# A change to a kernel

A Trainium2 kernel in raw Bass. Each change is traced through the code before it is run; then its result is given, and at the end why.

## The inputs

The reference program's inputs, by name, type and shape:

~~~text
L0_attn_x: float32 [16, 256, 256]
L0_attn_nu_log: float32 [32]
L0_attn_theta_log: float32 [32]
L0_attn_B_re: float32 [32, 256]
L0_attn_B_im: float32 [32, 256]
L0_attn_C_re: float32 [256, 32]
L0_attn_C_im: float32 [256, 32]
L0_attn_D: float32 [256]
L0_ffn_proj1: float32 [1024, 256]
L0_ffn_proj1_bias: float32 [1024]
L0_ffn_proj2: float32 [256, 1024]
L0_ffn_proj2_bias: float32 [256]
L0_ffn_gate_w: float32 [256, 8]
L1_attn_Wq: float32 [256, 3072]
L1_attn_Wkv_a: float32 [256, 128]
L1_attn_kv_norm_w: float32 [64]
L1_attn_Wkv_b: float32 [64, 4096]
L1_attn_Wo: float32 [2048, 256]
L1_ffn_base_w: float32 [256, 256]
L1_ffn_base_b: float32 [256]
L1_ffn_router_w: float32 [8, 256]
L1_ffn_router_b: float32 [8]
L1_ffn_lora_A: float32 [8, 256, 16]
L1_ffn_lora_B: float32 [8, 16, 256]
~~~

## The kernel

This version passes the check below. Parts that the changes do not touch are left out, as marked.

~~~python
import math
from contextlib import ExitStack
import numpy as np
import concourse.bass as bass
from concourse import mybir
F32 = mybir.dt.float32
F32R = mybir.dt.float32r
I32 = mybir.dt.int32
ALU = mybir.AluOpType
ACT = mybir.ActivationFunctionType
AX = mybir.AxisListType
NB = 16
T = 256
D = 256
NH = 16
NT = NB * T // 128
NC = NB // 2
LN_EPS = 1e-5
RMS_EPS = 1.1920928955078125e-07
SCALE = 1.0 / float(np.sqrt(192))
# ... lines 21 to 32 left out
EARLY = 224
# ... lines 34 to 38 left out
LAST_Q_AT = {2: (1, 2), 3: (3, 0), 6: (5, 7), 7: (6,), 9: (4,)}
Q0_AT = {}
LAST_LORA, LAST_SUM, LAST_SPREAD = 152, 153, 149
# ... lines 42 to 51 stand in the diff
    *[f"x{c}" for c in range(NC)], "x0b", "ident", "const", "nuth", *[f"wu{i}" for i in range(4)], "b1",
    "wd0", "wd1", "bt", "ct", "vec", "wqr",
    "wn0", "wn1", "wm", "wo0", "wo1", "tr", "out0", "out1", "c0", "c1",
    *[f"d{i}" for i in range(3)],
    "tx", "f1", "f2", "bu", "y", "wn_t", "wo_t", "ty", "mi_t", "tk", "tm", "q", "lo", "s", "pv", "o",
# ... lines 57 to 65 stand in the diff
        self.e = e
        self.sems = sems
        self.reached = {}
    def wait_ge(self, name, value):
        if value > self.reached.get(name, 0):
            self.e.wait_ge(self.sems[name], value)
            self.reached[name] = value
# ... lines 73 to 82 left out
def tiles(n):
    kind = unit(n)[1]
    if kind == "T":
        at = [(q, EARLY * e + 64 * q) for e in range(2) for q in range(3)]
    else:
        at = [(6, 0), (7, 256)] if kind == "W" else [(3, 0), (4, 128), (5, 320)]
# ... lines 89 to 134 left out
def build(nc, x, consts, rows, vecs, w1t, w2t, b1c, bt, ct, nuth, wqn, wkbt, wqr, wkva, wvbt, wo,
          baset, lorab, loraa, routert, out):
    ctx = ExitStack()
    with ctx:
        SEM = {name: ctx.enter_context(nc.semaphore(name)) for name in SEMAPHORES}
        def sb(name, shape, dt=F32, where=ctx):
            return where.enter_context(nc.sbuf_tensor(name, shape, dt))
        X = sb("X", [128, NT, D])
# ... lines 143 to 152 left out
        wq_hi = sb("wq_hi", [128, 2, NH // 2, 256], F32R)
# ... lines 154 to 159 left out
        st1 = sb("st1", [128, 4, 6])
        mv1 = sb("mv1", [128, 4, 2])
        rs1 = sb("rs1", [128, 6, 4])
        ri1 = sb("ri1", [128, 4], I32)
        l0 = ExitStack()
        stage = [sb(f"stage{i}", [128, 2048], F32, l0) for i in range(3)]
        stk = sb("stk", [128, 2, 512], F32, l0)
# ... lines 167 to 188 left out
        xn = [sb(f"xn{i}", [128, 4, D], F32, l0) for i in range(3)]
        z0 = sb("z0", [128, 4, D], F32, l0)
        th0 = sb("th0", [128, 4, D], F32, l0)
        par = sb("par", [128, 64], F32, l0)
        pari = sb("pari", [128, 4], I32, l0)
        trig = sb("trig", [128, 16, 16], F32, l0)
        st0 = sb("st0", [128, 4, 6], F32, l0)
        mv0 = sb("mv0", [128, 4, 2], F32, l0)
        rs0 = sb("rs0", [128, 5, 4], F32, l0)
        ri0 = sb("ri0", [128, 4], I32, l0)
# ... lines 199 to 203 left out
        yn = [sb(f"yn{i}", [128, 2, D], F32, l1) for i in range(2)]
        ML = sb("ML", [128, 2, 264], F32, l1)
# ... lines 206 to 209 left out
        kr = sb("kr", [128, 4, 2, 32], F32, l1)
# ... lines 211 to 233 left out
        z1 = spare[2]
# ... lines 235 to 238 left out
        tbank, fbank, obank, ubank, wbank = bank[0], (bank[1], bank[2]), (bank[4], bank[3], bank[6]), bank[5], bank[7]
# ... lines 240 to 252 left out
        def freed_by(kind, i):
# ... lines 254 to 260 left out
            return {"o": [("ob", i + 1)], "ty": [("yth", i + 1), ("ytl", i + 1)], "mi": [("mi", i + 1)],
                    "tk": [("kt", i + 1)], "tm": [("mt", i + 1), ("mtl", i + 1)], "lo": [("z1", i + 1)]}[kind]
        st3 = stage[0][:, :].rearrange("p (k n) -> p k n", k=2)
        st8 = stage[1][:, :].rearrange("p (k n) -> p k n", k=8)
        wrs = stage[2][:, :].rearrange("p (k q n) -> p k q n", k=2, q=NH // 2)
        wms = stage[2][:, 0:1040].rearrange("p (k n) -> p k n", k=2)
        lbs = stage[2][:, 1040:1296]
        bts = stk[:, 0, 0:256].rearrange("p (k n) -> p k n", k=2)
# ... lines 269 to 274 stand in the diff
            return par[:, i:i + n]
        def latent_pair(b, qt, pair):
            at = ring[jplace[("v", 4 * b + 2 * pair)] % RING]
            return PS[:, at:at + 2, :].rearrange("p i (u t) -> p i u t", u=2)[:, :, :, 128 * qt:128 * qt + 128]
        def evacuated(b, qt):
            return 4 * b + max(EVAC.index((qt, pair)) for pair in range(2)) + 1
        def normed_rows(b):
            return xn[2][:, 2 * b:2 * b + 2, :] if b < 2 else yn[b % 2][:, :, :]
        def by_head(t, pair):
            return t[:, 4 * pair:4 * pair + 4, :].rearrange("p (i u) t -> p i u t", i=2)
        def after_weights(w):
            w.wait_ge("wo_t", 4)
            w.wait_ge("wml", 1)
# ... lines 288 to 290 left out
        def after_up(w):
            w.wait_ge("f1", 8 * NC)
        def after_mlp(w):
            w.wait_ge("f1", 8 * NC)
            w.wait_ge("f2", 16 * NC)
            w.wait_ge("hsl", 8 * NC)
            w.wait_ge("hsh", 8 * NC)
            w.wait_ge("bu", NC)
        def after_l0(w):
            after_mlp(w)
            w.wait_ge("xo", 2 * NC)
            w.wait_ge("th0", 2 * NC)
            w.wait_ge("dx", 2 * NC)
# ... lines 304 to 316 left out
        def place(e, w, b, h, heads=range(4)):
# ... lines 318 to 320 left out
            for i in heads:
                for j in range(2):
                    at, to = 64 * (1 - i % 2) + 32 * j, 2 * (i // 2)
# ... lines 324 to 328 left out
        def _(e):
# ... lines 330 to 417 left out
        def _(e):
# ... lines 419 to 427 left out
            def l0_turn(c, k):
                w.wait_ge("xn" if c else "xn0", c + 1)
                w.wait_ge("ident", 16)
                if c:
                    w.wait_ge("xth", 2 * c + k)
                    w.wait_ge("xtl", 2 * c + k)
                for j in range(4):
                    if j == 2:
                        w.wait_ge("xn", c + 1)
                    i = e.transpose(turned_bank(c, k)[:, 128 * j:128 * j + 128],
                                    xn[c % 3][:, j, 128 * k:128 * k + 128], ident)
                i.then_inc(SEM["tx"], 1)
# ... lines 440 to 487 left out
            def l0_y(c, b):
                w.wait_ge("rr", 1)
                w.wait_ge("zz", 2 * c + b + 1)
                w.wait_ge("sy", 2 * c + b)
                for j in range(2):
                    i = e.matmul(ubank[:, 256 * j:256 * j + 256], Z[b][:, 128 * j:128 * j + 128], RR[:, :],
                                 start=True, stop=True)
                i.then_inc(SEM["y"], 1)
            def w_nope(g, k):
                w.wait_ge("kwk", g + 1)
                w.wait_ge("wnh", 2 * g + k)
# ... lines 499 to 506 stand in the diff
                w.wait_ge("wnh", 4)
                w.wait_ge("wnl", 4)
                w.wait_ge("woh", 2 * g + i2)
                w.wait_ge("wol", 2 * g + i2)
                wv = stage[g][:, :].rearrange("p (h d) -> p h d", h=8)
                for j in range(2):
                    for half in range(2):
                        h = 4 * half + 2 * i2 + j
# ... lines 515 to 517 left out
            def free_shared(kind, i):
# ... lines 519 to 524 left out
                elif place < 3:
                    w.wait_ge("gelu", 8 * NC)
                elif place < 5:
                    w.wait_ge("z0", 2 * NC - 2 if place == 3 else 2 * NC - 1)
                else:
                    w.wait_ge("kt", 1)
            def y_ready(b):
                w.wait_ge("yth", b + 1)
                w.wait_ge("ytl", b + 1)
            def l1_turn(b, bk):
                w.wait_ge("yn", b + 1)
# ... lines 536 to 561 left out
            def l1_lora(b):
# ... lines 563 to 575 left out
                for t in range(2):
                    i = three(bk[:, 256 * t:256 * t + 256], MT[:, t, :], MTL[:, t, :], LB[0][:, :], LB[1][:, :],
                              False, True, skip=True)
# ... lines 579 to 597 left out
            def l1_s(n):
                b, kind, half, p = unit(n)
# ... lines 600 to 609 left out
                if kind == "T":
                    at = 0
                    Q = QT[:, both_halves(b), p, :, :, :]
                    for kb in range(3):
# ... lines 614 to 618 left out
                        at = to
# ... lines 620 to 625 left out
            def l1_pv(b, blocks, units):
# ... lines 627 to 634 left out
                for kb in range(end):
                    q = max(first, kb)
                    at = slice(64 * (kb % 2), 64 * (kb % 2) + 64)
# ... lines 638 to 661 left out
            for g in range(L0_STEPS):
                if g == 56:
                    w.wait_ge("woh", 4)
                    w.wait_ge("wol", 4)
# ... lines 666 to 671 left out
                if g == 64:
                    w.wait_ge("mi", 2)
                    l1_tm(0, wbank)
                if g == 66:
                    w.wait_ge("mt", 1)
                    w.wait_ge("mtl", 1)
                    l1_tk(0, wbank)
                if g == 0:
                    l0_first()
                elif g < 8 * NC:
# ... lines 682 to 689 stand in the diff
                    w_nope(0, 1)
                if g == 28:
                    w_nope(1, 0)
# ... lines 693 to 699 left out
                    w_o(1, 0)
                if g == 53:
                    w_o(1, 1)
# ... lines 703 to 709 stand in the diff
                    l0_down((g - 2) // 8, (g - 2) % 8)
                if g == 65:
# ... lines 712 to 719 stand in the diff
            l1_q(0, 5)
            l1_q(0, 7)
            l1_q(0, 2)
# ... lines 723 to 765 left out
        def _(e):
# ... lines 767 to 771 left out
            def w2_high(n):
                sl = slice(2 * n, 2 * n + 2)
                w.wait_ge(f"wd{n // 2}", 16)
                e.activation(w2h[:, sl, :], st8[:, sl, :], ACT.Copy).then_inc(SEM["w2h"], 1)
            def x_high(c, k):
# ... lines 777 to 779 left out
                e.activation(xh[c % 2][:, k, :], turned_bank(c, k)[:, :], ACT.Copy).then_inc(SEM["xth"], 1)
            def l0_gelu(g):
# ... lines 782 to 789 left out
                e.activation(hh[g % 3][:, :], hs[g % 2][:, :], ACT.Copy).then_inc(SEM["hsh"], 1)
            def l0_tanh(c, b):
                sl = slice(2 * b, 2 * b + 2)
                w.wait_ge("z0", 2 * c + b + 1)
                w.wait_ge("x1a", 2 * c + b - 1)
                e.activation(th0[:, sl, :], z0[:, sl, :], ACT.Tanh, scale=0.5).then_inc(SEM["th0"], 1)
            def rotated_tables():
                w.wait_ge("cs", 1)
                w.wait_ge("mag", 1)
                e.activation(tci[:, :], tc, ACT.Copy, scale=col(6)).then_inc(SEM["tab"], 1)
                e.activation(tsi[:, :], tsn, ACT.Copy, scale=col(7)).then_inc(SEM["tab"], 1)
            def b_high():
                w.wait_ge("bt", 16)
                e.activation(bh[:, :, :], bts, ACT.Copy).then_inc(SEM["bh"], 1)
            def m_high():
# ... lines 805 to 815 stand in the diff
                             ACT.Copy, scale=-SCALE).then_inc(SEM["wnh"], 1)
            def o_high(g, i2):
                rows_ = slice(4 * g + 2 * i2, 4 * g + 2 * i2 + 2)
                w.wait_ge("wo_t", 2 * g + i2 + 1)
                w.wait_ge("wmh", 1)
                w.wait_ge("wml", 1)
                w.wait_ge("wm", 80)
                e.activation(woe_hi[:, rows_, :], wbank[:, :].rearrange("p (j d) -> p j d", j=2),
                             ACT.Copy).then_inc(SEM["woh"], 1)
            def y_high(b, bk):
# ... lines 826 to 833 left out
                e.activation(yh[b % 3][:, :, :], bk[:, :].rearrange("p (k n) -> p k n", k=2),
                             ACT.Copy).then_inc(SEM["yth"], 1)
            def misc(b, t, bk):
# ... lines 837 to 840 left out
                w.wait_ge("kvw", b)
                w.wait_ge("kvr", b)
                e.activation(ML[:, t, :], bk[:, 0:264], ACT.Copy).then_inc(SEM["mi"], 1)
# ... lines 844 to 855 left out
            def queries(b, u):
                g = u // 2
                src = jof("q", 8 * b + u)[:, :].rearrange("p (j n c) -> p j n c", j=2, n=8)
# ... lines 859 to 882 left out
            def exps(n):
                M, S = SM[n % 5], st_b[n % 4]
# ... lines 885 to 889 left out
            def latents(b, qt):
# ... lines 891 to 893 left out
                for pair in range(2):
# ... lines 895 to 898 left out
                    e.activation(by_head(oh[qt], pair), latent_pair(b, qt, pair), ACT.Copy).then_inc(SEM["oth"], 1)
            def normed(b):
                w.wait_ge("rs", b + 1 if b > 1 else 1)
# ... lines 902 to 910 left out
                j.then_inc(SEM["yn"], 1)
            def weighed(b):
                w.wait_ge("rs", b + 2)
# ... lines 914 to 920 left out
                for t in range(2):
                    j = e.activation(KV[b % 2][:, t, 0:64], ML[:, t, 0:64], ACT.Copy, scale=rs1[:, 4, t:t + 1])
                j.then_inc(SEM["kvw"], 1)
            e.dma_start(X[:, 0:2, :].rearrange("p a b -> p (a b)"), x[:, 0:2 * D]).then_inc(SEM["x0"], 16)
            w.wait_ge("par", 1)
            e.activation(trig[:, 15, 0:1], tsn[:, 0:1], ACT.Gelu)
            w1_high(0)
# ... lines 928 to 940 stand in the diff
                if g == 59:
                    misc(0, 1, wbank)
                if g == 61:
# ... lines 944 to 950 left out
                if g == 55:
                    y_high(0, wbank)
                if g in (1, 3, 5, 6):
                    w2_high((1, 3, 5, 6).index(g))
                if g == 38:
                    o_high(0, 0)
                if g == 46:
                    o_high(0, 1)
                if g == 51:
# ... lines 960 to 971 stand in the diff
                    normed(1)
                if g == 21:
# ... lines 974 to 1040 left out
        def _(e):
            w = Waits(e, SEM)
            count = {"bn": 0, "ln": 0, "mg": 0, "rot": 0, "bn1": 0, "kv": 0, "gt": 0}
            def took(name, k=1):
                count[name] += k
                w.wait_ge(name, count[name])
            def rsqrt(name, v, eps, t, ti):
                full, y, a, half = t[:, 0, :], t[:, 4, :], t[:, 1, :], t[:, 3, :]
                e.tensor_scalar(half, v, eps, -0.5, ALU.add, ALU.mult).then_inc(SEM[name], 1)
                e.tensor_scalar(full, v, eps, None, ALU.add).then_inc(SEM[name], 1)
                took(name, 2)
                e.tensor_scalar(ti, full.bitcast(I32), -0.5, 1597463007.0, ALU.mult, ALU.add).then_inc(SEM[name], 1)
                took(name)
                src = ti.bitcast(F32)
                yield
                for n in range(3):
                    dst = t[:, 2, :] if n == 0 else full if n == 1 else y
                    e.tensor_tensor(a, src, src, ALU.mult).then_inc(SEM[name], 1)
                    took(name)
                    e.tensor_tensor(a, a, half, ALU.mult).then_inc(SEM[name], 1)
                    took(name)
                    yield
                    e.scalar_tensor_tensor(dst, a, 1.5, src, ALU.add, ALU.mult).then_inc(SEM[name], 1)
                    took(name)
# ... lines 1065 to 1088 stand in the diff
                j.then_inc(SEM["xn"], 1)
            def l0_norm(c):
                l0_stats(c)
                w.wait_ge("bn", count["bn"])
                yield
                yield from rsqrt("ln", mv0[:, :, 1], LN_EPS, rs0, ri0[:, :])
                l0_normed(c)
            def magnitude():
# ... lines 1097 to 1099 left out
                w.wait_ge("nu", 1)
# ... lines 1101 to 1159 left out
                e.tensor_tensor(LB[1][:, :], lbs, LB[0][:, :].bitcast(F32), ALU.subtract).then_inc(SEM["lbl"], 1)
                e.tensor_tensor(wm_lo[:, :, :], wms, wm_hi[:, :, :].bitcast(F32),
                                ALU.subtract).then_inc(SEM["wml"], 1)
            def x_low(c, k):
                w.wait_ge("tx", 2 * c + k + 1)
                w.wait_ge("xth", 2 * c + k + 1)
                w.wait_ge("f1", 8 * (c - 1))
                w.wait_ge("bu", c - 1)
                e.tensor_tensor(xl[c % 2][:, k, :], turned_bank(c, k)[:, :], xh[c % 2][:, k, :].bitcast(F32),
                                ALU.subtract).then_inc(SEM["xtl"], 1)
            def h_low(g):
                w.wait_ge("gelu", g + 1)
                w.wait_ge("hsh", g + 1)
                w.wait_ge("f2", 2 * (g - 2))
                e.tensor_tensor(hl[g % 3][:, :], hs[g % 2][:, :], hh[g % 3][:, :].bitcast(F32),
                                ALU.subtract).then_inc(SEM["hsl"], 1)
            def scan(c):
                w.wait_ge("bu", c + 1)
                w.wait_ge("tab", 2)
                w.wait_ge("mag", 1)
                w.wait_ge("zz", 2 * c)
                w.wait_ge("rot", count["rot"])
                for b in range(2):
                    r, s = slice(64 * b, 64 * b + 64), slice(256 * b, 256 * b + 256)
                    e.tensor_tensor(g1[r, :], ubank[0:64, s], tci[r, :], ALU.mult).then_inc(SEM["rot"], 1)
                    e.tensor_tensor(g2[r, :], ubank[64:128, s], tsi[r, :], ALU.mult).then_inc(SEM["rot"], 1)
                took("rot", 4)
                e.tensor_tensor(g3[:, :], g1[:, :], g2[:, :], ALU.add).then_inc(SEM["rot"], 1)
                took("rot")
                e.tensor_tensor_scan(gs[:, :], par[:, 5:6].broadcast_to([128, T]), g3[:, :], 0.0, ALU.mult,
                                     ALU.add).then_inc(SEM["rot"], 1)
                took("rot")
                for b in range(2):
                    r = slice(64 * b, 64 * b + 64)
                    w.wait_ge("y", 2 * (c - 1) + b + 1)
                    e.tensor_tensor(Z[b][0:64, :], gs[r, :], tc[r, :], ALU.mult)
                    e.tensor_tensor(Z[b][64:128, :], gs[r, :], tsn[r, :], ALU.mult).then_inc(SEM["zz"], 1)
            def skip(c, b):
                s0 = xn[c % 3][:, 2 * b:2 * b + 2, :]
                w.wait_ge("xn", c + 1)
                w.wait_ge("vec", 32)
                w.wait_ge("tx", 2 * c + 2)
                e.tensor_tensor(s0, s0, VEC0[:, OFF_D:OFF_D + D].unsqueeze(1).broadcast_to([128, 2, D]),
                                ALU.mult).then_inc(SEM["dx"], 1)
            def states_out(c, b):
                s0 = xn[c % 3]
                w.wait_ge("y", 2 * c + b + 1)
                w.wait_ge("dx", 2 * c + b + 1)
                e.tensor_tensor(s0[:, 2 * b:2 * b + 2, :], ubank[:, :].rearrange("p (a d) -> p a d", a=2),
                                s0[:, 2 * b:2 * b + 2, :], ALU.add).then_inc(SEM["sy"], 1)
            def l0_sum(c):
                w.wait_ge("f2", 16 * c + 16)
                w.wait_ge("vec", 32)
                w.wait_ge("xo", 2 * c)
                bb = VEC0[:, OFF_B2:OFF_B2 + D].unsqueeze(1).broadcast_to([128, 2, D])
                for b in range(2):
                    e.tensor_tensor(z0[:, 2 * b:2 * b + 2, :],
                                    obank[(2 * c + b) % 3][:, :].rearrange("p (a d) -> p a d", a=2), bb,
                                    ALU.add).then_inc(SEM["z0"], 1)
            def l0_gate(c, b):
                sl = slice(2 * b, 2 * b + 2)
                w.wait_ge("th0", 2 * c + b + 1)
                e.scalar_tensor_tensor(z0[:, sl, :], th0[:, sl, :], 1.0, z0[:, sl, :], ALU.add,
                                       ALU.mult).then_inc(SEM["x1a"], 1)
            def l0_out(c, b):
                s0, sl = xn[c % 3], slice(2 * b, 2 * b + 2)
                xs = slice(4 * c + 2 * b, 4 * c + 2 * b + 2)
                w.wait_ge("x1a", 2 * c + b + 1)
                w.wait_ge("sy", 2 * c + b + 1)
                e.tensor_tensor(s0[:, sl, :], s0[:, sl, :], z0[:, sl, :], ALU.mult).then_inc(SEM["x1b"], 1)
                w.wait_ge("x1b", 2 * c + b + 1)
                e.scalar_tensor_tensor(X[:, xs, :], s0[:, sl, :], 0.5, X[:, xs, :], ALU.mult,
                                       ALU.add).then_inc(SEM["xo"], 1)
            def rope_low(k):
                w.wait_ge("wrh", k + 1)
                e.scalar_tensor_tensor(wq_lo[:, k, :, 128:256], wrs[:, k, :, :], -SCALE,
                                       wq_hi[:, k, :, 128:256].bitcast(F32), ALU.mult,
                                       ALU.subtract).then_inc(SEM["wrl"], 1)
# ... lines 1238 to 1261 left out
            def y_low(b, bk):
# ... lines 1263 to 1271 left out
                e.tensor_tensor(yl[b % 3][:, :, :], bk[:, :].rearrange("p (k n) -> p k n", k=2),
                                yh[b % 3][:, :, :].bitcast(F32), ALU.subtract).then_inc(SEM["ytl"], 1)
            def l1_kv(b):
                cl = ML[:, :, 0:64]
                w.wait_ge("mi", 2 * b + 2)
                e.tensor_tensor(sq[:, :, :], cl, cl, ALU.mult).then_inc(SEM["kv"], 1)
                took("kv")
                w.wait_ge("rs", b + 1 if b else 0)
                e.tensor_reduce(lv[:, 0, :], sq[:, :, :], AX.X, ALU.add).then_inc(SEM["kv"], 1)
                count["kv"] += 1
            def l1_gate(b):
# ... lines 1283 to 1286 left out
                w.wait_ge("fill", 1)
                e.tensor_tensor(LR[:, :, 0, :], ML[:, :, 256:264], rb, ALU.add).then_inc(SEM["gt"], 1)
# ... lines 1289 to 1291 left out
                j.then_inc(SEM["gt"], 1)
                took("gt")
                yield
                e.memset(top[:, :, 2:8], 3e38).then_inc(SEM["gt"], 1)
                took("gt")
                for t in range(2):
                    j = e.match_replace(LR[:, t, 2:4, :], top[:, t, :], LR[:, t, 0:2, :], -BIG)
# ... lines 1299 to 1304 stand in the diff
                for _ in range(GATE_REST):
                    yield
                G = ex[:, :, 0, :]
                w.wait_ge("gx", b + 1)
                e.tensor_tensor(G, G, ex[:, :, 1, :], ALU.subtract).then_inc(SEM["gt"], 1)
                took("gt")
                e.tensor_reduce(lv[:, 5, :], G, AX.X, ALU.add).then_inc(SEM["gt"], 1)
                took("gt")
                yield
# ... lines 1314 to 1326 stand in the diff
                w.wait_ge("lo", b)
                e.tensor_tensor(MTL[:, :, :], bk[:, 0:256].rearrange("p (t n) -> p t n", t=2),
                                MT[:, :, :].bitcast(F32), ALU.subtract).then_inc(SEM["mtl"], 1)
            def gate_sum(b):
                bb = VEC[:, 0:D].rearrange("p (j n) -> p j n", j=2).unsqueeze(1).broadcast_to([128, 2, 2, 128])
# ... lines 1332 to 1334 left out
                w.wait_ge("w1", b)
                e.tensor_tensor(z1[:, :, :].rearrange("p (t j) n -> p t j n", t=2),
                                jof("lo", b)[:, :].rearrange("p (t j n) -> p t j n", t=2, j=2), bb, ALU.add).then_inc(SEM["z1"], 1)
            def weigh(b):
                w.wait_ge("th1", b + 1)
                e.scalar_tensor_tensor(w1b[b % 2][:, :, :], w1b[b % 2][:, :, :], 1.0, z1[:, :, :], ALU.add,
                                       ALU.mult).then_inc(SEM["w1"], 1)
            def turn_queries(b, g):
                r = g_nth[4 * b + g] - 1
                src = jof("q", 8 * b + 2 * g + 1)[:, :].rearrange("p (j n c) -> p j n c", j=2, n=8)
# ... lines 1345 to 1362 left out
            def most(n):
# ... lines 1364 to 1369 left out
                if unit(n)[1] == "T":
                    at = 0
                    for kb in range(3):
# ... lines 1373 to 1375 left out
                        at = to
# ... lines 1377 to 1388 left out
            def turn_weights(n):
                b, kind, h, p = unit(n)
                M = SM[n % 5]
# ... lines 1392 to 1397 left out
                def turn(slot, q, at, k, some=2):
                    src = M[:, at:at + 32 * some * k].rearrange("p (q k c) -> p q k c", q=some, c=32)
# ... lines 1400 to 1414 left out
            def latents_low(b, qt):
                w.wait_ge("pv", b + 1 + (b == NB - 1 and qt))
                for pair in range(2):
                    w.wait_ge("o", 2 * (b - 1) + qt + 1)
                    w.wait_ge("oth", 4 * b + EVAC.index((qt, pair)) + 1)
                    e.tensor_tensor(by_head(ol[qt], pair), latent_pair(b, qt, pair),
                                    by_head(oh[qt], pair).bitcast(F32), ALU.subtract).then_inc(SEM["otl"], 1)
            def gated_out(k):
                w.wait_ge("o", k + 1)
                w.wait_ge("w1", k // 2 + 1)
# ... lines 1425 to 1428 left out
                half = slice(2 * (k % 2), 2 * (k % 2) + 2)
                e.scalar_tensor_tensor(fo[k % 2][:, :].rearrange("p (j n) -> p j n", j=2),
                                       jof("o", k)[:, 0:256].rearrange("p (j n) -> p j n", j=2), 0.5,
                                       w1b[k // 2 % 2][:, half, :], ALU.mult, ALU.mult).then_inc(SEM["ob"], 1)
            def go(thread, steps=1000):
                for _ in range(steps):
                    next(thread, None)
            e.memset(hs[0][:, 0:256], 0.0).then_inc(SEM["zero"], 1)
            go(l0_norm(0))
            w1_low(0)
# ... lines 1439 to 1448 stand in the diff
                if g == 48:
                    l1_norm(0)
                    l1_norm(1)
                if g in (1, 3, 5, 6):
# ... lines 1453 to 1480 stand in the diff
                c, r = divmod(g - 11, 8)
                if r == 0 and 0 <= c < NC:
                    l0_gate(c, 1)
                if g == 2:
                    norm = l0_norm(1)
                go(norm, {2: 1, 3: 4}.get(g, 9))
# ... lines 1487 to 1503 left out
                if g == 5:
                    make = magnitude()
# ... lines 1506 to 1508 left out
                if g == 54:
                    y_low(0, wbank)
# ... lines 1511 to 1513 left out
                    nope_low(0, 1)
                if g == 28:
# ... lines 1516 to 1527 stand in the diff
                    o_low(0, 1)
                if g == 51:
# ... lines 1530 to 1532 left out
            go(gate)
# ... lines 1534 to 1586 left out
        def _(e):
# ... lines 1588 to 1592 left out
                e.tensor_scalar(dst, src, a, b, o1, o2).then_inc(SEM["par"], 1)
# ... lines 1594 to 1597 left out
                e.tensor_tensor(dst, a, b, o).then_inc(SEM["par"], 1)
# ... lines 1599 to 1629 left out
            ODD, EVEN, SUMS, PAIRS = (trig[:, i:i + n, :] for i, n in ((0, 3), (3, 3), (6, 4), (10, 2)))
            q1, q2, q4 = (trig[:, i, :] for i in (12, 13, 14))
            for k in range(7):
                at = SUMS[:, 3, :] if k == 6 else (ODD if k % 2 else EVEN)[:, k // 2, :]
# ... lines 1634 to 1675 left out
            w.wait_ge("par", done[0])
            e.tensor_tensor(CS[:, :, 128:256], CS[:, :, 128:256], G[:, :, 0:128], ALU.add).then_inc(SEM["cs"], 1)
            w.wait_ge("const", 16)
            w.wait_ge("ct", 16)
            e.tensor_scalar(RR[:, :], RR[:, :], sgnc, 1.0, ALU.mult, ALU.mult).then_inc(SEM["rr"], 1)
            def rope_tables():
# ... lines 1682 to 1687 left out
                i.then_inc(SEM["rt"], 1)
            rooted = [0]
            def then(i):
                i.then_inc(SEM["lr"], 1)
# ... lines 1692 to 1704 stand in the diff
                    then(e.tensor_scalar(a, a, 1.5, None, ALU.add))
                    last = e.tensor_tensor(dst, src, a, ALU.mult)
                    if dst is y:
                        last.then_inc(SEM["rl"], 1)
                    else:
                        then(last)
                    src = dst
            krs = [0]
            def weigh_factors(what, g):
                w.wait_ge("vec", 32)
                w.wait_ge(f"w{'n' if what == 'kwk' else 'o'}{g}", 32)
# ... lines 1716 to 1718 left out
            def key_turn(b):
                r = ML[:, :, 64:128].rearrange("p t (j n) -> p t j n", j=2)
                w.wait_ge("mi", 2 * b + 2)
                w.wait_ge("rt", 1)
                w.wait_ge("kvr", b)
                if b == 0:
                    after_weights(w)
                e.tensor_tensor(kr[:, 0:2, :, :], r, rope_c[:, :, :, :], ALU.mult).then_inc(SEM["kr"], 1)
                e.tensor_tensor(kr[:, 2:4, :, :], r, rope_s[:, :, :, :], ALU.mult).then_inc(SEM["kr"], 1)
                krs[0] += 2
                w.wait_ge("kr", krs[0])
                if b == 1:
                    after_up(w)
                elif b:
                    w.wait_ge("tk", b - 1)
                for j in range(2):
# ... lines 1735 to 1740 stand in the diff
                e.tensor_tensor(A[:, 0, 0, :, :], A[:, 0, 0, :, :], A[:, 1, 1, :, :], ALU.subtract)
                e.tensor_tensor(A[:, 0, 1, :, :], A[:, 0, 1, :, :], A[:, 1, 0, :, :], ALU.add).then_inc(SEM["qq"], 1)
            def normalise(n):
                P, S = SM[n % 5], st_b[n % 4]
                w.wait_ge("r", n + 1)
                for j, (_, at) in enumerate(tiles(n)):
                    i = e.tensor_scalar(P[:, at], P[:, at], S[:, 2, j:j + 1], 1.0, ALU.mult, ALU.mult)
                i.then_inc(SEM["n"], 1)
            def clean():
                after_mlp(w)
                for i in range(5):
                    e.memset(SM[i][:, :], 0.0).then_inc(SEM["clean"], 1)
            steps = [0]
            def ended(i):
                i.then_inc(SEM["nw"], 1)
                steps[0] += 1
                w.wait_ge("nw", steps[0])
            def factors(j):
                full, half, a, y = rs1[:, 0, :], rs1[:, 1, :], rs1[:, 2, :], rs1[:, 4, :]
                latents = (lv[:, 0, :], 1.0 / 64, RMS_EPS)
                if j == 0:
                    parts = ((0, mv1[:, :, 1], 1.0, LN_EPS, 4),)
                    w.wait_ge("bn1", 4)
                else:
                    parts = ((0, *latents, 2), (2, mv1[:, 0:2, 1], 1.0, LN_EPS, 2))[:2 if 1 < j <= NB - 2 + 1 else 1]
                    w.wait_ge("kv", 2 * j)
                    w.wait_ge("bn1", 2 * min(j + 1, NB) if j > 1 else 0)
                w.wait_ge("yn", min(j, NB) if j > 1 else 2 * j)
                w.wait_ge("kvw", j - 1)
# ... lines 1770 to 1775 left out
                src = ri1[:, :].bitcast(F32)
                for n in range(3):
# ... lines 1778 to 1786 left out
                    src = dst
                    yield
                at, k = parts[-1][0], parts[-1][4]
# ... lines 1790 to 1793 left out
            def go(thread, k):
                for _ in range(k):
                    next(thread, None)
            def residual(k):
                w.wait_ge("ob", k + 1)
                e.tensor_tensor(fo[k % 2][:, :], fo[k % 2][:, :], X[:, k, :], ALU.add).then_inc(SEM["oc"], 1)
            chain = iter(())
            for g in range(L0_STEPS):
# ... lines 1802 to 1812 left out
                if g == 48:
                    after_weights(w)
                    e.memset(LR[:, :, 1, :], 3e38).then_inc(SEM["fill"], 1)
                if g == 18:
                    weigh_factors("kwk", 0)
                if g == 23:
                    weigh_factors("kwk", 1)
                if g == 37:
                    weigh_factors("kwv", 0)
                if g == 47:
                    weigh_factors("kwv", 1)
                if g == 54:
# ... lines 1825 to 1830 stand in the diff
            for n in range(STEPS):
                b, m = n // UNITS, n % UNITS
                if m == KV_AT and b + 1 < NB:
# ... lines 1834 to 1839 stand in the diff
                c, i = divmod(n - 1, UNITS)
                if 0 <= c < NB - 1:
                    for u in queries_at(c + 1, i):
# ... lines 1843 to 1925 left out
~~~

## The check

Each version is built for the chip and then run in the instruction-level simulator with its race detector on. The run must end, and the outputs must be finite and agree with the reference within bounds. A version can fail by a data race, a semaphore race, a deadlock, NaN or inf, wrong values, a read of memory that it has not written, or a refusal by the build. The simulator fills memory that was never written with NaN and refuses most reads of bytes that still belong to an earlier tile. The race detector takes semaphore waits and drains, with what follows from them, as order. Queue order serves between TensorE's matmuls and transposes, except in the row-tile case below; on another engine it does not order a compute instruction's write after an earlier compute instruction's read, whatever the distance. It also counts as data races, when nothing orders them, two engines on one PSUM bank and 32-partition quadrant, reads included; two matmuls from different row tiles of one tiling mode into one bank and quadrant; and two Pool instructions in which different Q7 cores both read or both write the same 16 partitions, the cores being counted from each operand's start partition. A wait on an engine's compute instruction covers its earlier compute instructions. Most reads of SBUF or PSUM bytes last written under another tensor's name are refused, padding included.

## Change 1, to the kernel above

~~~diff
--- before.py
+++ after.py
@@ -42,10 +42,12 @@
 KV_AT, GATE_AT, SCALE_AT, NORM_AT, YN_AT = 1, 2, 6, 0, 4
 TURN_AT, TM_AT, TK_AT, LORA_AT, MISC_AT = 6, 6, 8, 8, (8, 9)
 GATE_REST = 9
+PRODUCT_AT = 5
 TURN_FIRST = (5, 13, 20, 28, 36, 44, 52)
 BU_AT = (7, 14, 20, 28, 36, 44, 52, 60)
 SCAN_AT = (10, 14, 20, 28, 36, 44, 52, 60)
-Y_AT = ((12, 16, 22, 30, 38, 46, 54, 62), (13, 17, 23, 31, 39, 47, 55, 63))
+Y_AHEAD = {8 * c + 6: c for c in range(2, NC)}
+Y_BEHIND = {12: (0, 0), 13: (0, 1), 16: (1, 0), 17: (1, 1), **{8 * c + 7: (c, 1) for c in range(2, NC)}}
 L0_STEPS = 70
 RING = 6
 SEMAPHORES = (
@@ -57,9 +59,9 @@
     "w1h", "w2h", "bh", "xth", "gelu", "hsh", "th0", "wrh", "wnh", "wmh", "lbh", "woh",
     "yth", "tab", "mi", "kt", "qn", "gx", "mt", "th1", "p", "oth",
     "zero", "w1l", "w2l", "bl", "xtl", "hsl", "bn", "ln", "xn0", "xn", "mg", "mag", "rot", "dx", "zz", "sy", "z0", "x1a", "x1b", "xo",
-    "wrl", "wnl", "wml", "lbl", "mtl", "wol", "bn1", "yn", "ytl", "kv", "kvw", "gt", "gsub", "gated", "z1", "w1",
+    "wrl", "wnl", "wml", "lbl", "mtl", "wol", "bn1", "yn", "ytl", "kv", "kvw", "gt", "gsub", "gf", "z1", "w1",
     "st", "mx", "r", "qa", "pt", "otl", "ob",
-    "clean", "par", "cs", "nu", "rr", "rt", "fill", "rl", "lr", "kr", "kvr", "n", "qq", "nw", "rs", "oc", "kwk", "kwv",
+    "gated", "clean", "par", "cs", "nu", "rr", "rt", "fill", "rl", "lr", "kr", "kvr", "n", "qq", "nw", "rs", "oc", "kwk", "kwv",
 )
 class Waits:
     def __init__(self, e, sems):
@@ -269,6 +271,8 @@
         LR = lg[:, 0:64].rearrange("p (t k x) -> p t k x", t=2, k=4)
         ex = lg[:, 64:96].rearrange("p (t k x) -> p t k x", t=2, k=2)
         top = lg[:, 96:112].rearrange("p (t x) -> p t x", t=2)
+        def norm_buffers(c):
+            return (st1, mv1, rs1, ri1) if c == 3 else (st0, mv0, rs0, ri0)
         def turned_bank(c, k):
             return wbank if c == 0 and k else tbank
         def col(i, n=1):
@@ -499,8 +503,10 @@
                 w.wait_ge("wnl", 2 * g + k)
                 wn = stage[g][:, :].rearrange("p (h d) -> p h d", h=8)
                 for j in range(8):
-                    i = e.matmul(wbank[:, 64 * j:64 * j + 64], wn[:, j, 128 * k:128 * k + 128],
-                                 stk[:, g, 64 * j:64 * j + 64], start=True, stop=True)
+                    for half in range(2):
+                        at = 128 * k + 64 * half
+                        i = e.matmul(wbank[64 * half:64 * half + 64, 64 * j:64 * j + 64], wn[:, j, at:at + 64],
+                                     stk[:, g, 64 * j:64 * j + 64], start=True, stop=True)
                 i.then_inc(SEM["wn_t"], 1)
             def w_o(g, i2):
                 w.wait_ge("kwv", g + 1)
@@ -682,8 +688,8 @@
                     l0_up(g // 8, g % 8)
                 if g in BU_AT:
                     l0_bu(BU_AT.index(g))
-                if g in Y_AT[0]:
-                    l0_y(Y_AT[0].index(g), 0)
+                if g in Y_AHEAD:
+                    l0_y(Y_AHEAD[g], 0)
                 if g == 21:
                     w_nope(0, 0)
                 if g == 25:
@@ -703,7 +709,7 @@
                 c, r = divmod(g - 6, 8)
                 if r == 0 and 0 <= c < NC - 1:
                     l0_turn(c + 1, 1)
-                if g in TURN_FIRST:
+                if g in TURN_FIRST and g != 13:
                     c = TURN_FIRST.index(g)
                     l0_turn(c + 1, 0)
                 if 0 <= g - 2 < 8 * NC:
@@ -712,8 +718,10 @@
                     l1_q(0, 1)
                 if g == 66:
                     l1_q(0, 3)
-                if g in Y_AT[1]:
-                    l0_y(Y_AT[1].index(g), 1)
+                if g == 13:
+                    l0_turn(2, 0)
+                if g in Y_BEHIND:
+                    l0_y(*Y_BEHIND[g])
             free_shared("ty", 1)
             l1_turn(1, jof("ty", 1))
             l1_q(0, 0)
@@ -805,11 +813,10 @@
                 w.wait_ge("wm", 80)
                 e.activation(LB[0][:, :], lbs, ACT.Copy).then_inc(SEM["lbh"], 1)
                 e.activation(wm_hi[:, :, :], wms, ACT.Copy).then_inc(SEM["wmh"], 1)
-            def rope_high():
+            def rope_high(k):
                 w.wait_ge("wqr", 16)
-                for k in range(2):
-                    e.activation(wq_hi[:, k, :, 128:256], wrs[:, k, :, :], ACT.Copy,
-                                 scale=-SCALE).then_inc(SEM["wrh"], 1)
+                e.activation(wq_hi[:, k, :, 128:256], wrs[:, k, :, :], ACT.Copy,
+                             scale=-SCALE).then_inc(SEM["wrh"], 1)
             def nope_high(g, k):
                 w.wait_ge("wn_t", 2 * g + k + 1)
                 e.activation(wq_hi[:, k, 4 * g:4 * g + 4, 0:128], wbank[:, :].rearrange("p (q n) -> p q n", q=4),
@@ -928,13 +935,9 @@
             x_high(0, 0)
             x_high(0, 1)
             for g in range(L0_STEPS):
-                if g == 10:
-                    rotated_tables()
                 c, r = divmod(g - 10, 8)
-                if r == 0 and 0 <= c < NC:
+                if r == 0 and 2 <= c < NC:
                     l0_tanh(c, 0)
-                c, r = divmod(g - 10, 8)
-                if r == 0 and 0 <= c < NC:
                     l0_tanh(c, 1)
                 if g == 57:
                     misc(0, 0, wbank)
@@ -960,12 +963,17 @@
                     o_high(1, 0)
                 if g == 53:
                     o_high(1, 1)
-                if g == 11:
-                    rope_high()
                 if g == 64:
                     weighed(0)
                 if g < 8 * NC:
                     l0_gelu(g)
+                if g == 10:
+                    rotated_tables()
+                if g in (10, 18):
+                    for half in range(2):
+                        l0_tanh((g - 10) // 8, half)
+                if g in (11, 12):
+                    rope_high(g - 11)
                 if g == 54:
                     normed(0)
                 if g == 56:
@@ -1065,24 +1073,27 @@
                     src = dst
                     yield
             def l0_stats(c):
+                stats, means, _, _ = norm_buffers(c)
                 w.wait_ge(f"x{c}", 16)
-                w.wait_ge("xn", c)
+                if c != 3:
+                    w.wait_ge("xn", c)
                 for i in range(4):
                     if c == 0 and i == 2:
                         w.wait_ge("x0b", 16)
-                    j = e.bn_stats(st0[:, i, :], X[:, 4 * c + i, :])
+                    j = e.bn_stats(stats[:, i, :], X[:, 4 * c + i, :])
                 j.then_inc(SEM["bn"], 1)
                 took("bn")
                 for i in range(4):
-                    j = e.bn_aggr(mv0[:, i, :], st0[:, i, :])
+                    j = e.bn_aggr(means[:, i, :], stats[:, i, :])
                 j.then_inc(SEM["bn"], 1)
                 count["bn"] += 1
             def l0_normed(c):
+                _, means, roots, _ = norm_buffers(c)
                 if c > 1:
                     w.wait_ge("rl", c - 1)
                 w.wait_ge("xo", 2 * (c - 2))
                 for i in range(4):
-                    j = e.tensor_scalar(xn[c % 3][:, i, :], X[:, 4 * c + i, :], mv0[:, i, 0:1], rs0[:, 4, i:i + 1],
+                    j = e.tensor_scalar(xn[c % 3][:, i, :], X[:, 4 * c + i, :], means[:, i, 0:1], roots[:, 4, i:i + 1],
                                         ALU.subtract, ALU.mult)
                     if c == 0 and i == 1:
                         j.then_inc(SEM["xn0"], 1)
@@ -1299,6 +1310,7 @@
                 j.then_inc(SEM["gt"], 1)
                 took("gt")
                 yield
+                w.wait_ge("gated", b)
                 for t in range(2):
                     j = e.tensor_scalar(ex[:, t, :, :], LR[:, t, 0:4:2, :], top[:, t, 0:1], None, ALU.subtract)
                 j.then_inc(SEM["gsub"], 1)
@@ -1314,13 +1326,7 @@
                 e.reciprocal(lv[:, 6, :], lv[:, 5, :]).then_inc(SEM["gt"], 1)
                 took("gt")
                 e.scalar_tensor_tensor(G, G, 2.0, lv[:, 6, :].unsqueeze(2).broadcast_to([128, 2, 8]), ALU.mult,
-                                       ALU.mult).then_inc(SEM["gt"], 1)
-                took("gt")
-                yield
-                for t in range(2):
-                    a = ML[:, t, 128:256].rearrange("p (x r) -> p x r", x=8)
-                    j = e.tensor_tensor(a, a, ex[:, t, 0, :].unsqueeze(2).broadcast_to([128, 8, 16]), ALU.mult)
-                j.then_inc(SEM["gated"], 1)
+                                       ALU.mult).then_inc(SEM["gf"], 1)
             def mids_low(b, bk):
                 w.wait_ge("tm", b + 1)
                 w.wait_ge("mt", b + 1)
@@ -1439,10 +1445,45 @@
             x_low(0, 0)
             x_low(0, 1)
             gate = norm = make = iter(())
+            def first_steps(g):
+                if g == 10:
+                    l0_stats(3)
+                if g in (12, 13, 16, 18):
+                    states_out(*{12: (0, 0), 13: (0, 1), 16: (1, 0), 18: (1, 1)}[g])
+                if g == 14:
+                    l0_gate(0, 1)
+                if g == 17:
+                    l0_sum(1)
+                h_low(g)
+                if g == 10:
+                    go(make)
+                    scan(0)
+                if g == 11:
+                    l0_normed(2)
+                if g == 12:
+                    skip(0, 1)
+                if g == 13:
+                    l0_gate(0, 0)
+                    x_low(2, 0)
+                if g == 14:
+                    x_low(2, 1)
+                    scan(1)
+                if g == 15:
+                    skip(1, 0)
+                if g == 16:
+                    l0_out(0, 0)
+                    l0_out(0, 1)
+                if g == 17:
+                    skip(1, 1)
             for g in range(L0_STEPS):
+                if 10 <= g < 19:
+                    first_steps(g)
+                    continue
                 c, r = divmod(g - 3, 8)
                 if r == 0 and 1 <= c < NC - 1:
                     l0_normed(c + 1)
+                if g == 19:
+                    l0_gate(1, 0)
                 c, r = divmod(g - 0, 8)
                 if r == 0 and 1 <= c < NC - 1:
                     l0_stats(c + 1)
@@ -1453,28 +1494,27 @@
                     w2_low((1, 3, 5, 6).index(g))
                 if g == 58:
                     l1_kv(0)
-                if g in (7, 13, 21, 29, 37, 45, 53, 61):
-                    c = (7, 13, 21, 29, 37, 45, 53, 61).index(g)
-                    skip(c, 0)
-                if g in (11, 16, 23, 31, 39, 47, 55, 63):
-                    c = (11, 16, 23, 31, 39, 47, 55, 63).index(g)
+                c, r = divmod(g - 5, 8)
+                if g == 7 or r == 0 and 2 <= c < NC:
+                    skip(0 if g == 7 else c, 0)
+                c, r = divmod(g - 7, 8)
+                if r == 0 and 2 <= c < NC:
                     skip(c, 1)
                 if g in (0, 2, 5):
                     w1_low((0, 2, 5).index(g) + 1)
                 if g in SCAN_AT:
-                    go(make)
                     scan(SCAN_AT.index(g))
                 if g == 65:
                     mids_low(0, wbank)
-                if g in Y_AT[0]:
-                    states_out(Y_AT[0].index(g), 0)
-                if g in Y_AT[1]:
-                    states_out(Y_AT[1].index(g), 1)
+                if g in Y_AHEAD:
+                    states_out(Y_AHEAD[g], 0)
+                if g in Y_BEHIND:
+                    states_out(*Y_BEHIND[g])
                 c, r = divmod(g - 9, 8)
                 if r == 0 and 0 <= c < NC:
                     l0_sum(c)
-                if g in (15, 18):
-                    rope_low((15, 18).index(g))
+                if g in (20, 22):
+                    rope_low((20, 22).index(g))
                 c, r = divmod(g - 10, 8)
                 if r == 0 and 0 <= c < NC:
                     l0_gate(c, 0)
@@ -1516,12 +1556,10 @@
                     nope_low(1, 0)
                 if g == 30:
                     nope_low(1, 1)
-                if g in (15, 24, 29, 37, 45, 53, 61, 69):
-                    c = (15, 24, 29, 37, 45, 53, 61, 69).index(g)
-                    l0_out(c, 0)
-                if g in (15, 24, 29, 37, 45, 53, 61, 69):
-                    c = (15, 24, 29, 37, 45, 53, 61, 69).index(g)
-                    l0_out(c, 1)
+                if g in (24, 29, 37, 45, 53, 61, 69):
+                    l0_out((24, 29, 37, 45, 53, 61, 69).index(g) + 1, 0)
+                if g in (24, 29, 37, 45, 53, 61, 69):
+                    l0_out((24, 29, 37, 45, 53, 61, 69).index(g) + 1, 1)
                 if g == 38:
                     o_low(0, 0)
                 if g == 46:
@@ -1692,13 +1730,15 @@
                 rooted[0] += 1
                 w.wait_ge("lr", rooted[0])
             def l0_roots(c):
-                full, a, y0, half, y = (rs0[:, i, :] for i in range(5))
+                _, means, roots, guess = norm_buffers(c)
+                full, a, y0, half, y = (roots[:, i, :] for i in range(5))
                 w.wait_ge("bn", 2 * c + 2)
-                w.wait_ge("xn", c)
-                then(e.tensor_scalar(full, mv0[:, :, 1], LN_EPS, None, ALU.add))
+                if c != 3:
+                    w.wait_ge("xn", c)
+                then(e.tensor_scalar(full, means[:, :, 1], LN_EPS, None, ALU.add))
                 then(e.tensor_scalar(half, full, -0.5, None, ALU.mult))
-                then(e.tensor_scalar(ri0[:, :], full.bitcast(I32), -0.5, 1597463007.0, ALU.mult, ALU.add))
-                src = ri0[:, :].bitcast(F32)
+                then(e.tensor_scalar(guess[:, :], full.bitcast(I32), -0.5, 1597463007.0, ALU.mult, ALU.add))
+                src = guess[:, :].bitcast(F32)
                 for dst in (y0, full, y):
                     then(e.tensor_tensor(a, src, src, ALU.mult))
                     then(e.tensor_tensor(a, a, half, ALU.mult))
@@ -1735,6 +1775,11 @@
                     i = e.tensor_tensor(KV[b % 2][:, :, 64 + 32 * j:96 + 32 * j], kr[:, 0:2, j, :],
                                         kr[:, 2:4, 1 - j, :], ALU.add)
                 i.then_inc(SEM["kvr"], 1)
+            def gate_product(b):
+                a = ML[:, :, 128:256].rearrange("p t (x r) -> p t x r", x=8)
+                w.wait_ge("gf", b + 1)
+                e.tensor_tensor(a, a, ex[:, :, 0, :].unsqueeze(3).broadcast_to([128, 2, 8, 16]),
+                                ALU.mult).then_inc(SEM["gated"], 1)
             def queries_sum(b, g):
                 A = turned_to(b, g // 2)[:, :, :, :, g % 2, :]
                 w.wait_ge("qa", g_nth[4 * b + g])
@@ -1825,6 +1870,8 @@
                     go(factors(0), 6)
                 if g == 59:
                     key_turn(0)
+                if g == 62:
+                    gate_product(0)
             clean()
             queries_sum(0, 2)
             queries_sum(0, 3)
@@ -1834,6 +1881,8 @@
                     key_turn(b + 1)
                     chain = factors(b + 2)
                 go(chain, 3)
+                if m == PRODUCT_AT and b + 1 < NB:
+                    gate_product(b + 1)
                 for u in Q0_AT.get(n - 1, ()):
                     if u % 2 == 1:
                         queries_sum(0, u // 2)
~~~

### Trace

1. Hunks in order.
- `PRODUCT_AT`, `Y_AHEAD`, `Y_BEHIND` replace `Y_AT`.
- Semaphore `gf` is new, and `gated` moves to the Pool group.
- `norm_buffers(3)` selects st1, mv1, rs1, ri1.
- `w_nope` splits each matmul into two 64-partition halves of wbank.
- PE: turn(2,0) moves behind down at g=13; y(0,0) and y(1,0) move to the end of their steps (ubank).
- ACT: `rope_high(k)` at 11 and 12; rotated tables and the first tanhs follow gelu.
- DVE: stats and normed use the chosen buffers; `l1_gate` gains a wait on `gated` and loses the product; `first_steps` serves g=10..18; skip, gate, out and `rope_low` are re-indexed.
- Pool: roots use the chosen buffers; `gate_product` at g=62 and m=5.

2. Index coverage. Y for c≥2: ahead 22,30..62, behind 23,31..63, equal to the old tables. c=0,1 sit at 12,13,16,17. Skips: (0,0) at 7; (0,1),(1,0),(1,1) at 12,15,17; c≥2 at 8c+5 and 8c+7, giving 21..61 and 23..63. `l0_sum`: 9, 17 (explicit), 25... Gates: (0,0)@13, (0,1)@14, (1,0)@19 explicit, (1,1)@19 from g-11, then 26/27. Outs: c=0 at 16, then 24→1 up to 69→7. Scans: 10, 14, then 20 from the table. Normed: 11→2, 19→3. Stats: 8→2, 10→3, 24→4. Nothing visible is lost or doubled. The hidden schedule of `h_low` and `x_low` outside 10..18 cannot be seen.

3. Does the new DVE order deadlock with PE? Hidden bank waits of PE are taken as the double buffering of fbank and three h slots imply.
- g=10: `scan(0)` needs `tab` 2; ACT does gelu(10), then the tables, which need `mag`, incremented at the latest by `go(make)` just before the scan. gelu(10) does not need h_low(10).
- g=12: `states_out(0,0)` needs y 1, issued at the end of PE 12 behind down(10), which needs hsl 11. h_low(10) is in DVE step 10. dx 1 comes from g=7.
- g=13: `states_out(0,1)` needs y 2, behind down(11) (hsl 12, DVE 11) and turn(2,0) (xn 3, `l0_normed(2)` at DVE 11; xtl 4 from chunk 1). y(0,1) waits sy 1, incremented at DVE 12. dx 2 comes from the skip at 12.
No cycle.

4. Next trips. g=14: `x_low(2,1)` needs tx 6 from PE 14; that turn needs x_low(2,0), at DVE 13. `scan(1)` needs bu 2; bu(1) at PE 14 can only need sy 2, from DVE 13. g=16: y(1,0) needs zz 3 (DVE 14) and sy 2; down(14) ahead of it needs hsl 15, one step earlier on DVE. dx 3 is from 15. g=17: `l0_sum(1)` waits f2 32, reached by down(15) at PE 17, which needs hsl 16 from DVE 16; xo 2 is from DVE 16. g=18: y 4 follows sy 3 (DVE 16), and dx 4 is from 17. All satisfied by earlier work.

5. z0 and th0. `l0_sum(1)` overwrites z0 after `wait xo 2`, so gate and out of chunk 0 have read it. tanh(1,b) waits z0 3,4 and x1a 1,2, so th0 halves were consumed. At g=10 tanh(0,*) waits z0 1,2 from DVE 9, and gate(0,0) at 13 waits th0 1. A late chunk: tanh(7,*) at ACT 66 waits z0 15 and 16 from sum(7) at DVE 65. The ubank alternation is held by y/sy/zz counts as stated.

6. Statistics of chunk 3 now run before normed(2). Does anything mix? stats(3) writes st1 and mv1, so mv0 and rs0 for chunk 2 survive. bn: six increments precede, the aggregate waits 7 and leaves 8; `l0_roots(3)` waits 8. rl: normed(2) waits 1, normed(3) waits 2. roots(3) no longer waits xn 3, yet writes only rs1 and ri1. stats(4) and roots(4) wait xn 4, behind normed(3)'s reads of mv1 and rs1. `l1_norm` at 48 and `factors(0)` at 54 reuse them after that wait on both engines. Rows 0 to 4 of rs1 fit [128,6,4]; row 4 is written by the third Newton round before it is read.

7. xn ring. normed(3) writes xn[0] after xo 2, which is out(0) at 16. normed(2) fills unused xn[2]. Moving turn(2,0) behind down changes only queue position; x_low(2,0) at 13 waits tx 5, and xl[0]'s reuse waits f1 8 and bu 1.

8. `w_nope`: lhsT is [128 K, 64 M], output partitions 0:64 or 64:128, columns 64j. The product covers the same 128 rows. Is this a row-tile conflict? K stays 128, so both halves use one row tile; the column tiles write different quadrants, as the Trainium skill's PSUM page permits. `start=True` clears bits and not data, and nothing accumulates, so earlier columns stay intact. The last matmul carries `wn_t`, and matmuls finish in order.

9. rope. wrh rises 1 then 2; `rope_low(k)` waits k+1 at 20 and 22. The stage[2] reload must follow wrl 2. Is there a DVE consumer of that reload before g=22? That step's schedule is left out; the printed dependents include o_high at 38 and after_weights at 48. No failure is shown.

10. Gate product. DVE's G write increments gf; Pool waits gf b+1, multiplies ML 128:256 and increments gated. The transitive chain covers mi and ML. Other readers of ML, the transpose apart, use 0:64, 64:128 and 256:264, disjoint. Operands are SBUF, free dims 2×8×16 with a zero-step last dim, and ML's x and r are contiguous: legal for Pool. All 128 partitions align, so each core keeps its own 16.

11. Is ex or lv overwritten early? `w.wait_ge("gated", b)` precedes the ex write, so product(b-1) has read ex and, through gf, lv[:,6] was read before the next reciprocal. LR's earlier read is covered by gsub→gx. The removed `took("gt")` matches the removed gt increment, so count stays exact. The transpose's own wait is left out; the name `gated` keeps one increment per batch.

12. Does Pool stall the pipeline at m=5? Pool waits gf b+2 there, before later normalises. Gate starts at m=2 and transposes are due at 6; DVE's rate of `go(gate, ...)` is left out. A cycle would need DVE to require Pool work behind the product, such as a normalise of step ≥5, before emitting gf. That cannot be shown. In the prologue, product(0) at g=62 precedes `clean` and later work, while gf(0) depends on mi and gx; no loop is visible. DVE's wait for `gated` b is a batch behind.

13. Weighing. No visible access is unordered and no count is off. The riskiest new access is Pool's read of ex against DVE's next write, closed by `w.wait_ge("gated", b)`. The residual risk is a deadlock from the hidden gate pace or the stage[2] reload step. The forecast is that the version passes.

Verdict before the run: it passes the check (chance of passing: 81 in 100).

### Result

The version passed the check. It also gave the right result on a Trainium2 chip.

## Why change 1 passed

A near version deadlocked:

~~~text
DeadlockException: Deadlock detected!
simulate(): machine quiescent with 44 timeline(s) still parked — deadlock:
  core 0 I-10814: parked on SemWait { wait: SyncWait { sync_type: semaphore, id: 183, ant_name: Some("xn"), wait_mode: sem_ge_imm, wait_value: Some(9), wait_reg: None }, receive_overhead_ns: 11 }
  core 0 I-108: parked on SemWait { wait: SyncWait { sync_type: semaphore, id: 230, ant_name: Some("qq"), wait_mode: sem_ge_imm, wait_value: Some(4), wait_reg: None }, receive_overhead_ns: 0 }
  core 0 I-14135: parked on SemWait { wait: SyncWait { sync_type: semaphore, id: 213, ant_name: Some("qa"), wait_mode: sem_ge_imm, wait_value: Some(3), wait_reg: None }, receive_overhead_ns: 35 }
[cut]
~~~

From that version to this one:

~~~diff
--- before.py
+++ after.py
@@ -1496,8 +1496,8 @@
                     l1_kv(0)
                 c, r = divmod(g - 5, 8)
-                if g == 7 or r == 0 and 2 <= c:
+                if g == 7 or r == 0 and 2 <= c < NC:
                     skip(0 if g == 7 else c, 0)
                 c, r = divmod(g - 7, 8)
-                if r == 0 and 2 <= c:
+                if r == 0 and 2 <= c < NC:
                     skip(c, 1)
                 if g in (0, 2, 5):
~~~

The easiest place to break is the rewritten schedule of `skip`. An explicit list of steps ending at 61 and 63 became `divmod` arithmetic, while the loop runs to `L0_STEPS = 70`. With `c, r = divmod(g - 5, 8)`, step 69 gives c = 8, r = 0. The line that keeps it right is `if g == 7 or r == 0 and 2 <= c < NC:`, since NC = 16 // 2 = 8.

Without the bound, the Vector queue runs `skip(8, 0)`, whose first wait is `w.wait_ge("xn", c + 1)`, that is 9. `xn` rises once per `l0_normed`, eight times in all. The near version's I-10814 is parked on exactly `xn` at 9. In step 69 this comes before `l0_out(7, 0)` and `l0_out(7, 1)`, so the last two `xo` increments never come and everything later on that queue stops. The waits on `qq` 4 and `qa` 3 are likely consequences; the message does not pair them.

The second bound, on `divmod(g - 7, 8)`, would first exclude g = 71, which the loop never reaches, so it is inert here.

The deciding rule comes from the code and the message: a wait for a count above the sum of all increments of its semaphore never ends. Elsewhere the moved steps form no cycle in the printed waits, and `w.wait_ge("gated", b)` orders the gate product before the next write of `ex`.

The trace in hindsight. The forecast was right. Step 2 decided it for the near fault: it ran the new skips out as "21..61 and 23..63", which is what `< NC` gives, but it never tested step 69 or named the bound as the protection.

Step 4 is false twice. "needs hsl 15, one step earlier on DVE": `h_low(14)` is in step 14, two steps before 16. "needs hsl 16 from DVE 16": the sixteenth increment is `h_low(15)`, in step 15. Both true places are earlier, so the conclusion stands.

Steps 3, 9 and 12 rested partly on left-out bank waits, the reload of `stage[2]` and the pace of `go(gate, ...)`. The pass settles those doubts for the simulated run.

To carry over. When a list of loop steps is replaced by `divmod` arithmetic in a loop that runs past the last chunk, evaluate the condition up to the final step and compare each wait it reaches with the total number of increments.
